# A change to a kernel

A Trainium2 kernel in Tile for eight cores. Each change is traced through the code before it is run; then its result is given, and at the end why.

## The inputs

From the reference program:

~~~python
kernel_name = 'mk_sandwich_d2_jaxref_r4_b7c72c'
~~~

The reference program's inputs, by name, type and shape, before any split over the cores:

~~~text
L0_attn_x: bfloat16 [8, 512, 512]
L0_ffn_factors: bfloat16 [8, 512, 512]
L0_ffn_bias: bfloat16 [512]
L1_attn_norm_scale: bfloat16 [512]
L1_attn_split_scale: bfloat16 [512]
L1_attn_Wq: bfloat16 [512, 512]
L1_attn_Wk: bfloat16 [128, 512]
L1_attn_Wv: bfloat16 [128, 512]
L1_attn_Wo: bfloat16 [512, 512]
L1_ffn_gate_w: bfloat16 [1408, 512]
L1_ffn_up_w: bfloat16 [1408, 512]
L1_ffn_down_w: bfloat16 [512, 1408]
L1_ffn_gate_s: bfloat16 [1408]
L1_ffn_up_s: bfloat16 [1408]
L1_ffn_down_s: bfloat16 [512]
~~~

## The kernel

This version passes the check below.

~~~python
from concourse import bass, mybir
from concourse.masks import make_identity
F32 = mybir.dt.float32
BF = mybir.dt.bfloat16
ACTF = mybir.ActivationFunctionType
OP = mybir.AluOpType
AX = mybir.AxisListType
ALL = ("core_a", "core_b", "hbm")
EPS = 1e-5
NT = 4
D = 512
def input_shard_spec():
    return {
        "L0_attn_x": (ALL, None, None),
        "L0_ffn_factors": (None, ALL, None),
        "L1_attn_Wq": (ALL, None),
        "L1_attn_Wk": (ALL, None),
        "L1_attn_Wv": (ALL, None),
        "L1_attn_Wo": (None, ALL),
        "L1_ffn_gate_w": (ALL, None),
        "L1_ffn_up_w": (ALL, None),
        "L1_ffn_down_w": (None, ALL),
        "L1_ffn_gate_s": (ALL,),
        "L1_ffn_up_s": (ALL,),
    }
def kernel(tc, ins, outs):
    nc = tc.nc
    V, S, G, T = nc.vector, nc.scalar, nc.gpsimd, nc.tensor
    RG = [list(range(8))]
    out = outs[0]
    ins = {k: v[tuple(slice(None) for _ in v.shape)] for k, v in ins.items()}
    sb_cm = tc.tile_pool(name="sb", bufs=1)
    ps_cm = tc.tile_pool(name="ps", bufs=1, space=bass.MemoryType.PSUM)
    with sb_cm as sb, ps_cm as ps:
        def acc(name):
            return ps.tile([128, 512], F32, name=name, tag="acc", bufs=6)
        def sc(name):
            return ps.tile([128, 512], F32, name=name, tag="sc", bufs=2)
        def tp(name):
            return ps.tile([128, 4, 128], BF, name=name, tag="acc", bufs=6)
        def ptile(name, shape, dt=F32, bufs=1, tag=None):
            return sb.tile(shape, dt, name=name, tag=tag or name, bufs=bufs)
        xt = ptile("xt", [128, NT, D], BF)
        for t in range(NT):
            nc.sync.dma_start(out=xt[:, t, :], in_=ins["L0_attn_x"][0, t * 128:(t + 1) * 128, :])
        fac = ptile("fac", [128, 4, D], BF)
        nc.sync.dma_start(out=fac[:], in_=ins["L0_ffn_factors"].rearrange("(a b) d e -> (b d) a e", b=2))
        vec = ptile("vec", [128, 128], BF)
        aw = ptile("aw", [128, D], BF)
        wo = ptile("wo", [128, 4, 128], BF)
        gn0 = ptile("gn0", [128, D], BF)
        gn1 = ptile("gn1", [128, D], BF)
        un0 = ptile("un0", [128, D], BF)
        un1 = ptile("un1", [128, D], BF)
        dn = ptile("dn", [128, 4, 256], BF)
        biasr = ptile("biasr", [128, D], BF)
        ident = ptile("ident", [128, 128], BF)
        make_identity(nc, ident[:])
        nhalf = ptile("nhalf", [128, 1])
        G.memset(nhalf[:], -0.5)
        phalf = ptile("phalf", [128, 2])
        G.memset(phalf[:], 0.5)
        G.memset(vec[:], 0.0)
        G.memset(aw[64:128, :], 0.0)
        G.memset(wo[:, :, 64:128], 0.0)
        G.memset(gn1[32:64, :], 0.0)
        G.memset(gn1[64:128, :], 0.0)
        G.memset(un1[32:64, :], 0.0)
        G.memset(un1[64:128, :], 0.0)
        G.memset(dn[:, :, 176:256], 0.0)
        G.memset(biasr[:], 0.0)
        nc.sync.dma_start(out=vec[0:4, :], in_=ins["L1_attn_norm_scale"].rearrange("(a b) -> a b", b=128))
        nc.sync.dma_start(out=vec[4:8, :], in_=ins["L1_attn_split_scale"].rearrange("(a b) -> a b", b=128))
        nc.sync.dma_start(out=vec[8:12, :], in_=ins["L1_ffn_down_s"].rearrange("(a b) -> a b", b=128))
        for i, nm in enumerate(("L1_ffn_gate_s", "L1_ffn_up_s")):
            nc.sync.dma_start(out=vec[12 + 2 * i:13 + 2 * i, :], in_=ins[nm][0:128].unsqueeze(0))
            nc.sync.dma_start(out=vec[13 + 2 * i:14 + 2 * i, 0:48], in_=ins[nm][128:176].unsqueeze(0))
        nc.sync.dma_start(out=biasr[0:1, :], in_=ins["L0_ffn_bias"].unsqueeze(0))
        nc.sync.dma_start(out=aw[0:64, :], in_=ins["L1_attn_Wq"][:, :])
        nc.sync.dma_start(out=aw[64:80, :], in_=ins["L1_attn_Wk"][:, :])
        nc.sync.dma_start(out=aw[80:96, :], in_=ins["L1_attn_Wv"][:, :])
        nc.sync.dma_start(out=wo[:, :, 0:64], in_=ins["L1_attn_Wo"].rearrange("(b p) h -> p b h", p=128))
        nc.sync.dma_start(out=gn0[:], in_=ins["L1_ffn_gate_w"][0:128, :])
        nc.sync.dma_start(out=gn1[0:48, :], in_=ins["L1_ffn_gate_w"][128:176, :])
        nc.sync.dma_start(out=un0[:], in_=ins["L1_ffn_up_w"][0:128, :])
        nc.sync.dma_start(out=un1[0:48, :], in_=ins["L1_ffn_up_w"][128:176, :])
        nc.sync.dma_start(out=dn[:, :, 0:176], in_=ins["L1_ffn_down_w"].rearrange("(b p) i -> p b i", p=128))
        F8 = ptile("F8", [128, 4, D], BF)
        A8 = ptile("A8", [128, 8, 4, 96], BF)
        WO8 = ptile("WO8", [128, 4, D], BF)
        GU8 = ptile("GU8", [128, 8, 4, 352], BF)
        D8 = ptile("D8", [128, 8, D], BF)
        DR8 = ptile("DR8", [128, 3, D], BF)
        OB = [ptile(f"OB{t}", [128, 8, D], BF) for t in range(NT)]
        coll = tc.collective(
            replica_groups=RG, sems=10,
            shared_outs=[F8[:], A8[:], WO8[:], GU8[:], D8[:], DR8[:]] + [o[:] for o in OB])
        cc = coll.__enter__()
        def bcast(dst, src, pat, k, sizes=None):
            inc = cc.remote_dma_broadcast_einops(dst, src, remote_sem=cc.sems[k], repeat=pat, sizes=sizes)
            cc.wait_inc(cc.sems[k], inc, acquire=[dst])
        stats = ptile("stats", [128, 6], bufs=4)
        def small(name, w=1, bufs=4):
            return sb.tile([128, w], F32, name=name, tag=name, bufs=bufs)
        def bn(src, name):
            st = sb.tile([128, 6], F32, name="st", tag="st", bufs=4)
            V.bn_stats(st[:], src)
            mv = small("mv_" + name, 2)
            V.bn_aggr(mv[:], st[:])
            return mv
        def pow_rstd(v, scale, name):
            a = small("pa_" + name)
            G.tensor_scalar(a[:], v, scale, EPS, OP.mult, OP.add)
            r = small("pr_" + name)
            G.tensor_tensor(r[:], a[:], nhalf[:], OP.pow)
            return r
        h = ptile("h", [128, NT, D], BF)
        m0 = []
        for t in range(NT):
            mv = bn(xt[:, t, :], "x")
            r = pow_rstd(mv[:, 1:2], 1.0, "x")
            V.tensor_scalar(h[:, t, :], xt[:, t, :], mv[:, 0:1], r[:], OP.subtract, OP.mult)
            m0.append(mv)
        Sp = [acc(f"S{i}") for i in range(4)]
        hT = ptile("hT", [128, 4, 512], BF)
        for t in range(NT):
            for i in range(4):
                T.matmul(Sp[i][:], lhsT=h[:, t, i * 128:(i + 1) * 128], rhs=h[:, t, :], start=(t == 0), stop=(t == NT - 1))
        for t in range(NT):
            p = tp("hTp")
            for j in range(4):
                T.transpose(p[:, j, :], h[:, t, j * 128:(j + 1) * 128], ident[:])
            V.tensor_copy(hT[:, :, t * 128:(t + 1) * 128], p[:])
        sel = ptile("sel", [128, 128], BF)
        G.memset(sel[:, 64:128], 0.0)
        V.tensor_tensor(sel[:, 0:64], ident[:, 0:64], ident[:, 64:128], OP.add)
        def center_evac(p, rows, dst, scale):
            tmp = sb.tile([128, D], BF, name="cev", tag="cev", bufs=2)
            sm = small("cevs")
            S.activation(tmp[0:rows, :], p[0:rows, :], ACTF.Copy, scale=scale, accum_out=sm[0:rows, :])
            mn = small("cevm")
            V.tensor_scalar(mn[0:rows, :], sm[0:rows, :], 1.0 / D, None, OP.mult)
            V.tensor_scalar(dst, tmp[0:rows, :], mn[0:rows, :], None, OP.subtract)
        pF = sc("pF")
        for a in range(4):
            T.matmul(pF[:], lhsT=sel[:], rhs=fac[:, a, :], start=(a == 0), stop=(a == 3))
        Fm = ptile("Fm", [64, D], BF)
        center_evac(pF, 64, Fm[:], 8.0 ** -0.5)
        bcast(F8[:], Fm[:], "R (k j) e -> S (R j) k e", 0, {"j": 16})
        vp = tp("vp")
        T.transpose(vp[:, 0, :], vec[:], ident[:])
        vT = ptile("vT", [128, 16])
        V.tensor_copy(vT[:], vp[:, 0, 0:16])
        nsT = ptile("nsT", [128, 4])
        V.tensor_tensor(nsT[:], vT[:, 0:4], vT[:, 4:8], OP.mult)
        pA = sc("pA")
        pAv = pA[:, 0:384].rearrange("p (k o) -> p k o", k=4)
        for k in range(4):
            T.matmul(pAv[:, k, :], lhsT=aw[:, k * 128:(k + 1) * 128], rhs=ident[:, 0:96], start=True, stop=True)
        Am = ptile("Am", [128, 4, 96], BF)
        V.tensor_tensor(Am[:], pAv, nsT[:].unsqueeze(2).broadcast_to((128, 4, 96)), OP.mult)
        bcast(A8[:].rearrange("p r k o -> p r (k o)"), Am[:].rearrange("p k o -> p (k o)"), "R p f -> S p R f", 1)
        pW = sc("pW")
        for b in range(4):
            T.matmul(pW[:, b * 128:(b + 1) * 128], lhsT=wo[:, b, :], rhs=ident[:], start=True, stop=True)
        Wom = ptile("Wom", [64, D], BF)
        center_evac(pW, 64, Wom[:], 1.0)
        bcast(WO8[:], Wom[:], "R (k j) e -> S (R j) k e", 2, {"j": 16})
        dg = [ptile(f"dgg{i}", [128, 128], BF) for i in range(4)]
        for i in range(4):
            V.tensor_scalar(dg[i][:], ident[:], vT[:, 12 + i:13 + i], None, OP.mult)
        GUm = ptile("GUm", [128, 4, 352], BF)
        for k in range(4):
            pg = sc("pg")
            ks = slice(k * 128, (k + 1) * 128)
            T.matmul(pg[:, 0:128], lhsT=gn0[:, ks], rhs=dg[0][:], start=True, stop=True)
            T.matmul(pg[:, 128:176], lhsT=gn1[:, ks], rhs=dg[1][:, 0:48], start=True, stop=True)
            T.matmul(pg[:, 176:304], lhsT=un0[:, ks], rhs=dg[2][:], start=True, stop=True)
            T.matmul(pg[:, 304:352], lhsT=un1[:, ks], rhs=dg[3][:, 0:48], start=True, stop=True)
            S.copy(GUm[:, k, :], pg[:, 0:352])
        bcast(GU8[:].rearrange("p r k o -> p r (k o)"), GUm[:].rearrange("p k o -> p (k o)"), "R p f -> S p R f", 3)
        dd = [ptile(f"dds{i}", [128, 128], BF) for i in range(4)]
        for i in range(4):
            V.tensor_scalar(dd[i][:], ident[:], vT[:, 8 + i:9 + i], 0.5, OP.mult, OP.mult)
        Dm = ptile("Dm", [128, D], BF)
        Drm = ptile("Drm", [48, D], BF)
        for half, (rows, dst) in enumerate(((128, Dm), (48, Drm))):
            pd = sc("pd")
            for b in range(4):
                T.matmul(pd[:, b * 128:(b + 1) * 128], lhsT=dn[:, b, half * 128:(half + 1) * 128], rhs=dd[b][:], start=True, stop=True)
            center_evac(pd, rows, dst[:], 1.0)
        bcast(D8[:], Dm[:], "R p f -> S p R f", 4)
        bcast(DR8[:], Drm[:], "R (k j) e -> S (R j) k e", 5, {"j": 16})
        AQ = ptile("AQ", [128, 4, 4, 2, 64], BF)
        AK = ptile("AK", [128, 4, 8, 16], BF)
        for k in range(4):
            V.tensor_copy(AQ[:, k], A8[:, :, k, 0:64].rearrange("p (g m) o -> p m g o", g=2))
            V.tensor_copy(AK[:, k], A8[:, :, k, 64:80])
        GR = ptile("GR", [128, 4, 2, 3, 8, 16], BF)
        for k in range(4):
            for u in range(2):
                c0 = u * 176 + 128
                G.tensor_copy(GR[:, k, u], GU8[:, :, k, c0:c0 + 48].rearrange("p r (j c) -> p j r c", j=3))
        onesr = ptile("onesr", [128, 128], BF)
        G.memset(onesr[:], 0.0)
        G.memset(onesr[0:1, :], 1.0)
        bsm = small("bsm")
        V.tensor_reduce(bsm[0:1, :], biasr[0:1, :], axis=AX.X, op=OP.add)
        bmn = small("bmn")
        V.tensor_scalar(bmn[0:1, :], bsm[0:1, :], 1.0 / D, None, OP.mult)
        V.tensor_scalar(biasr[0:1, :], biasr[0:1, :], bmn[0:1, :], None, OP.subtract)
        WT = ptile("WT", [128, 4, 512], BF)
        for i in range(4):
            nm = small("nmax")
            V.tensor_reduce(nm[:], Sp[i][:], axis=AX.X, op=OP.max, negate=True)
            P = sb.tile([128, D], BF, name="P", tag="P", bufs=2)
            Z = small("Z0")
            S.activation(P[:], Sp[i][:], ACTF.Exp, bias=nm[:], accum_out=Z[:])
            rz = small("rz0")
            V.reciprocal(rz[:], Z[:])
            dz = sb.tile([128, 128], BF, name="dz", tag="dz", bufs=2)
            V.tensor_scalar(dz[:], ident[:], rz[:], None, OP.mult)
            pw = sc("pw")
            for j in range(4):
                T.matmul(pw[:, j * 128:(j + 1) * 128], lhsT=P[:, j * 128:(j + 1) * 128], rhs=dz[:], start=True, stop=True)
            S.copy(WT[:, :, i * 128:(i + 1) * 128], pw[:].rearrange("p (j c) -> p j c", j=4))
        x1 = ptile("x1", [128, NT, D], BF)
        x2 = ptile("x2", [128, NT, D], BF)
        hin = ptile("hin", [128, NT, D], BF)
        h2T = ptile("h2T", [128, 4, 512], BF)
        qT = ptile("qT", [128, 4, 512], BF)
        kT = ptile("kT", [128, 512], BF)
        V1 = ptile("V1", [128, 4, 2, 65], BF)
        G.memset(V1[:, :, :, 64:65], 1.0)
        negM, s1 = [None] * NT, [None] * NT
        def ssq(src, bias, name):
            j = sb.tile([128, D], BF, name="junk", tag="junk", bufs=2)
            q = small("ssq_" + name)
            if bias is None:
                S.activation(j[:], src, ACTF.Square, accum_out=q[:])
            else:
                S.activation(j[:], src, ACTF.Square, bias=bias, accum_out=q[:])
            return q
        def transpose4(dst, views, eng):
            p = tp("trp")
            for k in range(4):
                T.transpose(p[:, k, :], views[k], ident[:])
            if eng == "v":
                V.tensor_copy(dst, p[:])
            else:
                S.copy(dst, p[:])
        def phase_a(t):
            ts = slice(t * 128, (t + 1) * 128)
            pc = acc("ctx")
            for j in range(4):
                T.matmul(pc[:], lhsT=hT[:, j, ts], rhs=WT[:, j, :], start=(j == 0), stop=(j == 3))
            yield 1.2
            mv = bn(pc[:], "c")
            yield 0.8
            r = pow_rstd(mv[:, 1:2], 1.0, "c")
            yield 0.9
            V.scalar_tensor_tensor(x1[:, t, :], pc[:], r[:], xt[:, t, :], OP.mult, OP.add)
            sh = ptile(f"sh{t}", [128, 1])
            G.tensor_scalar(sh[:], mv[:, 0:1], r[:], -1.0, OP.mult, OP.mult)
            nM = ptile(f"nM{t}", [128, 1])
            G.tensor_tensor(nM[:], sh[:], m0[t][:, 0:1], OP.subtract)
            s1[t] = sh
            negM[t] = nM
            yield 0.8
            q = ssq(x1[:, t, :], nM[:], "x1")
            r1 = pow_rstd(q[:], 1.0 / D, "x1")
            yield 1.6
            h1 = sb.tile([128, D], BF, name="h1", tag="h1", bufs=2)
            V.tensor_scalar(h1[:].rearrange("p (k r j) -> p r k j", k=4, j=16), x1[:, t, :].rearrange("p (r k j) -> p r k j", k=4, j=16), nM[:], r1[:], OP.add, OP.mult)
            h1v = h1[:].rearrange("p (k c) -> p k c", k=4)
            yield 0.4
            h1T = sb.tile([128, 4, 128], BF, name="h1T", tag="h1T", bufs=2)
            transpose4(h1T[:], [h1v[:, k] for k in range(4)], "s")
            yield 1.0
            pf = acc("ffn0")
            T.matmul(pf[:], lhsT=onesr[:], rhs=biasr[:], start=True, stop=False)
            for k in range(4):
                T.matmul(pf[:], lhsT=h1T[:, k, :], rhs=F8[:, k, :], start=False, stop=(k == 3))
            yield 1.3
            q = ssq(pf[:], None, "f")
            r = pow_rstd(q[:], 1.0 / D, "f")
            yield 1.6
            V.scalar_tensor_tensor(x2[:, t, :], pf[:], r[:], x1[:, t, :], OP.mult, OP.add)
            yield 0.8
            q = ssq(x2[:, t, :], nM[:], "x2")
            ua = small("ua", 2)
            G.tensor_scalar(ua[:, 0:1], q[:], 1.0 / D, None, OP.mult)
            G.tensor_scalar(ua[:, 1:2], q[:], 1.0 / D, EPS, OP.mult, OP.add)
            su = small("su", 2)
            G.tensor_tensor(su[:], ua[:], phalf[:], OP.pow)
            yield 1.8
            dn2 = small("dn2", 2)
            V.scalar_tensor_tensor(dn2[:, 0:1], su[:, 1:2], 1e-8, su[:, 0:1], OP.mult, OP.add)
            V.tensor_copy(dn2[:, 1:2], su[:, 1:2])
            rc = small("rc", 2)
            V.reciprocal(rc[:], dn2[:])
            h2 = sb.tile([128, D], BF, name="h2", tag="h2", bufs=2)
            V.tensor_scalar(h2[:], x2[:, t, :], nM[:], rc[:, 0:1], OP.add, OP.mult)
            G.tensor_scalar(hin[:, t, :], x2[:, t, :], nM[:], rc[:, 1:2], OP.add, OP.mult)
            yield 0.9
            transpose4(h2T[:, :, ts], [h2[:, k * 128:(k + 1) * 128] for k in range(4)], "v")
            yield 0.8
            pk = sc("pk")
            for k in range(4):
                T.matmul(pk[:, 0:128], lhsT=AK[:, k].rearrange("p r o -> p (r o)"), rhs=h2T[:, k, ts], start=(k == 0), stop=(k == 3))
            for k in range(4):
                T.matmul(pk[:, 128:256], lhsT=h2T[:, k, ts], rhs=A8[:, :, k, 80:96], start=(k == 0), stop=(k == 3))
            S.copy(kT[:, ts], pk[:, 0:128])
            V.tensor_copy(V1[:, t, :, 0:64], pk[:, 128:256].rearrange("p (g d) -> p g d", g=2))
            pq = sc("pq")
            for m in range(4):
                for k in range(4):
                    T.matmul(pq[:, m * 128:(m + 1) * 128], lhsT=AQ[:, k, m].rearrange("p g o -> p (g o)"), rhs=h2T[:, k, ts], start=(k == 0), stop=(k == 3))
            S.copy(qT[:, :, ts], pq[:].rearrange("p (m s) -> p m s", m=4))
        def run(gens):
            live = [[t0, i, g] for i, (t0, g) in enumerate(gens)]
            while live:
                live.sort(key=lambda e: (e[0], e[1]))
                e = live[0]
                try:
                    e[0] += next(e[2])
                except StopIteration:
                    live.remove(e)
        run([(3.4 * t, phase_a(t)) for t in range(NT)])
        def phase_b(s):
            ss = slice(s * 128, (s + 1) * 128)
            po = [acc(f"po{g}") for g in range(2)]
            prev = None
            def av(m, P2):
                for g in range(2):
                    for tb in range(4):
                        T.matmul(po[g][:, m * 65:(m + 1) * 65], lhsT=P2[g][:, tb, :], rhs=V1[:, tb, g, :], start=(tb == 0), stop=(tb == 3))
            for m in range(4):
                P2 = []
                pp = [sc("sT"), sc("sT")]
                for tb in range(4):
                    for g in range(2):
                        lo = g * 64
                        T.matmul(pp[g][:, tb * 128:(tb + 1) * 128], lhsT=kT[lo:lo + 64, tb * 128:(tb + 1) * 128], rhs=qT[lo:lo + 64, m, ss], start=True, stop=True)
                for g in range(2):
                    pe = sb.tile([128, 4, 128], BF, name="pe", tag="pe", bufs=4)
                    S.activation(pe[:], pp[g][:].rearrange("p (a b) -> p a b", a=4), ACTF.Exp, scale=0.125)
                    P2.append(pe)
                if prev is not None:
                    av(m - 1, prev)
                prev = P2
                yield 1.2
            av(3, prev)
            yield 0.5
            on = sb.tile([128, D], BF, name="on", tag="on", bufs=2)
            for g in range(2):
                pov = po[g][:, 0:260].rearrange("p (m d) -> p m d", m=4)
                rz = small("rz1", 4)
                V.reciprocal(rz[:], pov[:, :, 64])
                V.tensor_tensor(on[:].rearrange("p (k r j) -> p r k j", k=4, j=16)[:, g * 4:(g + 1) * 4], pov[:, :, 0:64].rearrange("p m (k j) -> p m k j", j=16), rz[:].unsqueeze(2).unsqueeze(3).broadcast_to((128, 4, 4, 16)), OP.mult)
            onv = on[:].rearrange("p (k c) -> p k c", k=4)
            yield 1.2
            oT = sb.tile([128, 4, 128], BF, name="oT", tag="oT", bufs=2)
            transpose4(oT[:], [onv[:, k] for k in range(4)], "v")
            yield 0.8
            py = acc("py")
            T.matmul(py[:], lhsT=ident[:], rhs=hin[:, s, :], start=True, stop=False)
            for k in range(4):
                T.matmul(py[:], lhsT=oT[:, k, :], rhs=WO8[:, k, :], start=False, stop=(k == 3))
            yield 1.4
            q = ssq(py[:], None, "y")
            r = pow_rstd(q[:], 1.0 / D, "y")
            yield 1.6
            x3 = sb.tile([128, D], BF, name="x3", tag="x3", bufs=2)
            V.scalar_tensor_tensor(x3[:], py[:], r[:], x2[:, s, :], OP.mult, OP.add)
            yield 0.8
            q = ssq(x3[:], negM[s][:], "x3")
            r = pow_rstd(q[:], 1.0 / D, "x3")
            yield 1.6
            z = sb.tile([128, D], BF, name="z", tag="z", bufs=2)
            V.tensor_scalar(z[:], x3[:], negM[s][:], r[:], OP.add, OP.mult)
            x3s = sb.tile([128, D], BF, name="x3s", tag="x3s", bufs=2)
            G.tensor_scalar(x3s[:], x3[:], s1[s][:], None, OP.add)
            yield 0.4
            zT = sb.tile([128, 4, 128], BF, name="zT", tag="zT", bufs=2)
            transpose4(zT[:], [z[:, k * 128:(k + 1) * 128] for k in range(4)], "v")
            yield 0.8
            hd = sb.tile([128, 11, 128], BF, name="hd", tag="hd", bufs=2)
            for n0, n1 in ((0, 4), (4, 8), (8, 11)):
                w = (n1 - n0) * 128
                pgu = [acc("pgate"), acc("pup")]
                for u in range(2):
                    for n in range(n0, n1):
                        for k in range(4):
                            if n < 8:
                                lw = GU8[:, n, k, u * 176:u * 176 + 128]
                            else:
                                lw = GR[:, k, u, n - 8].rearrange("p r c -> p (r c)")
                            T.matmul(pgu[u][:, (n - n0) * 128:(n - n0 + 1) * 128], lhsT=lw, rhs=zT[:, k, :], start=(k == 0), stop=(k == 3))
                    yield 0.3 * (n1 - n0)
                th = sb.tile([128, 512], BF, name="th", tag="th", bufs=2)
                S.activation(th[:, 0:w], pgu[0][:, 0:w], ACTF.Tanh, scale=0.5)
                a = sb.tile([128, 512], BF, name="a", tag="a", bufs=2)
                V.scalar_tensor_tensor(a[:, 0:w], th[:, 0:w], 1.0, pgu[1][:, 0:w], OP.add, OP.mult)
                V.tensor_tensor(hd[:, n0:n1, :], pgu[0][:, 0:w].rearrange("p (n s) -> p n s", s=128), a[:, 0:w].rearrange("p (n s) -> p n s", s=128), OP.mult)
                yield 0.01
            yield 1.0
            pz = acc("pz")
            for n in range(11):
                T.matmul(pz[:], lhsT=hd[:, n, :], rhs=(D8[:, n, :] if n < 8 else DR8[:, n - 8, :]), start=(n == 0), stop=(n == 10))
            yield 3.0
            q = ssq(pz[:], None, "z")
            r = pow_rstd(q[:], 1.0 / D, "z")
            yield 1.6
            ob = sb.tile([128, D], BF, name="ob", tag="ob", bufs=2)
            V.scalar_tensor_tensor(ob[:], pz[:], r[:], x3s[:], OP.mult, OP.add)
            yield 0.8
            bcast(OB[s][:], ob[:], "R p f -> S p R f", 6 + s)
            nc.sync.dma_start(out=out[:, ss, :].rearrange("r p f -> p r f"), in_=OB[s][:])
        run([(0, phase_b(0)), (5, phase_b(1)), (16, phase_b(2)), (28, phase_b(3))])
        coll.__exit__(None, None, None)
~~~

## The check

Each version is built for the chip and then run in the instruction-level simulator with its race detector on. The run must end, and the outputs must be finite and agree with the reference within bounds. A version can fail by a data race, a semaphore race, a deadlock, NaN or inf, wrong values, a read of memory that it has not written, or a refusal by the build. The simulator fills memory that was never written with NaN and refuses most reads of bytes that still belong to an earlier tile. Tile gives a tile its slot at its first write; tiles of one tag take their slots in the order in which the code first writes them, while other ready work may be reordered; a deadlock over slots is found when the kernel is built. The race detector takes semaphore waits and drains, with what follows from them, as order. Queue order serves between TensorE's matmuls and transposes, except in the row-tile case below; on another engine it does not order a compute instruction's write after an earlier compute instruction's read, whatever the distance. It also counts as data races, when nothing orders them, two engines on one PSUM bank and 32-partition quadrant, reads included; two matmuls from different row tiles of one tiling mode into one bank and quadrant; and two Pool instructions in which different Q7 cores both read or both write the same 16 partitions, the cores being counted from each operand's start partition. A wait on an engine's compute instruction covers its earlier compute instructions. Most reads of SBUF or PSUM bytes last written under another tensor's name are refused, padding included.

## Change 1, to the kernel above

~~~diff
--- before.py
+++ after.py
@@ -44,47 +44,44 @@
         for t in range(NT):
             nc.sync.dma_start(out=xt[:, t, :], in_=ins["L0_attn_x"][0, t * 128:(t + 1) * 128, :])
         fac = ptile("fac", [128, 4, D], BF)
-        nc.sync.dma_start(out=fac[:], in_=ins["L0_ffn_factors"].rearrange("(a b) d e -> (b d) a e", b=2))
+        for a in range(4):
+            nc.scalar.dma_start(out=fac[:, a, :], in_=ins["L0_ffn_factors"][2 * a:2 * a + 2].rearrange("b d e -> (b d) e"))
         vec = ptile("vec", [128, 128], BF)
         aw = ptile("aw", [128, D], BF)
-        wo = ptile("wo", [128, 4, 128], BF)
+        wo = ptile("wo", [128, 4, 64], BF)
         gn0 = ptile("gn0", [128, D], BF)
         gn1 = ptile("gn1", [128, D], BF)
         un0 = ptile("un0", [128, D], BF)
         un1 = ptile("un1", [128, D], BF)
-        dn = ptile("dn", [128, 4, 256], BF)
-        biasr = ptile("biasr", [128, D], BF)
+        dn = ptile("dn", [128, 4, 176], BF)
+        bb = ptile("bb", [128, D], BF)
+        warm = ptile("warm", [128, D], BF)
+        V.memset(warm[:], 0.0)
         ident = ptile("ident", [128, 128], BF)
         make_identity(nc, ident[:])
+        epst = ptile("epst", [128, 1])
+        V.memset(epst[:], EPS)
+        avg = ptile("avg", [128, 128], BF)
+        V.memset(avg[:], 1.0 / D)
+        G.memset(vec[:], 0.0)
         nhalf = ptile("nhalf", [128, 1])
         G.memset(nhalf[:], -0.5)
-        phalf = ptile("phalf", [128, 2])
-        G.memset(phalf[:], 0.5)
-        G.memset(vec[:], 0.0)
-        G.memset(aw[64:128, :], 0.0)
-        G.memset(wo[:, :, 64:128], 0.0)
-        G.memset(gn1[32:64, :], 0.0)
-        G.memset(gn1[64:128, :], 0.0)
-        G.memset(un1[32:64, :], 0.0)
-        G.memset(un1[64:128, :], 0.0)
-        G.memset(dn[:, :, 176:256], 0.0)
-        G.memset(biasr[:], 0.0)
         nc.sync.dma_start(out=vec[0:4, :], in_=ins["L1_attn_norm_scale"].rearrange("(a b) -> a b", b=128))
         nc.sync.dma_start(out=vec[4:8, :], in_=ins["L1_attn_split_scale"].rearrange("(a b) -> a b", b=128))
+        nc.sync.dma_start(out=aw[0:64, :], in_=ins["L1_attn_Wq"][:, :])
+        nc.sync.dma_start(out=aw[64:80, :], in_=ins["L1_attn_Wk"][:, :])
+        nc.sync.dma_start(out=aw[80:96, :], in_=ins["L1_attn_Wv"][:, :])
         nc.sync.dma_start(out=vec[8:12, :], in_=ins["L1_ffn_down_s"].rearrange("(a b) -> a b", b=128))
         for i, nm in enumerate(("L1_ffn_gate_s", "L1_ffn_up_s")):
             nc.sync.dma_start(out=vec[12 + 2 * i:13 + 2 * i, :], in_=ins[nm][0:128].unsqueeze(0))
             nc.sync.dma_start(out=vec[13 + 2 * i:14 + 2 * i, 0:48], in_=ins[nm][128:176].unsqueeze(0))
-        nc.sync.dma_start(out=biasr[0:1, :], in_=ins["L0_ffn_bias"].unsqueeze(0))
-        nc.sync.dma_start(out=aw[0:64, :], in_=ins["L1_attn_Wq"][:, :])
-        nc.sync.dma_start(out=aw[64:80, :], in_=ins["L1_attn_Wk"][:, :])
-        nc.sync.dma_start(out=aw[80:96, :], in_=ins["L1_attn_Wv"][:, :])
-        nc.sync.dma_start(out=wo[:, :, 0:64], in_=ins["L1_attn_Wo"].rearrange("(b p) h -> p b h", p=128))
+        nc.sync.dma_start(out=bb[:], in_=ins["L0_ffn_bias"].unsqueeze(0).broadcast_to((128, D)))
+        nc.sync.dma_start(out=wo[:], in_=ins["L1_attn_Wo"].rearrange("(b p) h -> p b h", p=128))
         nc.sync.dma_start(out=gn0[:], in_=ins["L1_ffn_gate_w"][0:128, :])
         nc.sync.dma_start(out=gn1[0:48, :], in_=ins["L1_ffn_gate_w"][128:176, :])
         nc.sync.dma_start(out=un0[:], in_=ins["L1_ffn_up_w"][0:128, :])
         nc.sync.dma_start(out=un1[0:48, :], in_=ins["L1_ffn_up_w"][128:176, :])
-        nc.sync.dma_start(out=dn[:, :, 0:176], in_=ins["L1_ffn_down_w"].rearrange("(b p) i -> p b i", p=128))
+        nc.sync.dma_start(out=dn[:], in_=ins["L1_ffn_down_w"].rearrange("(b p) i -> p b i", p=128))
         F8 = ptile("F8", [128, 4, D], BF)
         A8 = ptile("A8", [128, 8, 4, 96], BF)
         WO8 = ptile("WO8", [128, 4, D], BF)
@@ -99,7 +96,15 @@
         def bcast(dst, src, pat, k, sizes=None):
             inc = cc.remote_dma_broadcast_einops(dst, src, remote_sem=cc.sems[k], repeat=pat, sizes=sizes)
             cc.wait_inc(cc.sems[k], inc, acquire=[dst])
-        stats = ptile("stats", [128, 6], bufs=4)
+        def run(gens):
+            live = [[t0, i, g] for i, (t0, g) in enumerate(gens)]
+            while live:
+                live.sort(key=lambda e: (e[0], e[1]))
+                e = live[0]
+                try:
+                    e[0] += next(e[2])
+                except StopIteration:
+                    live.remove(e)
         def small(name, w=1, bufs=4):
             return sb.tile([128, w], F32, name=name, tag=name, bufs=bufs)
         def bn(src, name):
@@ -114,26 +119,12 @@
             r = small("pr_" + name)
             G.tensor_tensor(r[:], a[:], nhalf[:], OP.pow)
             return r
-        h = ptile("h", [128, NT, D], BF)
-        m0 = []
-        for t in range(NT):
-            mv = bn(xt[:, t, :], "x")
-            r = pow_rstd(mv[:, 1:2], 1.0, "x")
-            V.tensor_scalar(h[:, t, :], xt[:, t, :], mv[:, 0:1], r[:], OP.subtract, OP.mult)
-            m0.append(mv)
-        Sp = [acc(f"S{i}") for i in range(4)]
-        hT = ptile("hT", [128, 4, 512], BF)
-        for t in range(NT):
-            for i in range(4):
-                T.matmul(Sp[i][:], lhsT=h[:, t, i * 128:(i + 1) * 128], rhs=h[:, t, :], start=(t == 0), stop=(t == NT - 1))
-        for t in range(NT):
-            p = tp("hTp")
-            for j in range(4):
-                T.transpose(p[:, j, :], h[:, t, j * 128:(j + 1) * 128], ident[:])
-            V.tensor_copy(hT[:, :, t * 128:(t + 1) * 128], p[:])
-        sel = ptile("sel", [128, 128], BF)
-        G.memset(sel[:, 64:128], 0.0)
-        V.tensor_tensor(sel[:, 0:64], ident[:, 0:64], ident[:, 64:128], OP.add)
+        def act_pow(v, scale, bias, p, name):
+            a = small("la_" + name)
+            S.activation(a[:], v, ACTF.Ln, scale=scale, bias=bias)
+            r = small("lr_" + name)
+            S.activation(r[:], a[:], ACTF.Exp, scale=p)
+            return r
         def center_evac(p, rows, dst, scale):
             tmp = sb.tile([128, D], BF, name="cev", tag="cev", bufs=2)
             sm = small("cevs")
@@ -141,100 +132,173 @@
             mn = small("cevm")
             V.tensor_scalar(mn[0:rows, :], sm[0:rows, :], 1.0 / D, None, OP.mult)
             V.tensor_scalar(dst, tmp[0:rows, :], mn[0:rows, :], None, OP.subtract)
+        def keep_warm(n, w=512):
+            pz = sc("warmp")
+            for _ in range(n):
+                T.matmul(pz[:, 0:w], lhsT=warm[:, 0:128], rhs=warm[:, 0:w], start=True, stop=True)
+        keep_warm(9)
+        sel = ptile("sel", [128, 64], BF)
+        h = ptile("h", [128, NT, D], BF)
+        Sp = [acc(f"S{i}") for i in range(4)]
+        hT = ptile("hT", [128, 4, 512], BF)
+        m0, r0 = [], []
+        def ln0(t):
+            V.tensor_scalar(h[:, t, :], xt[:, t, :], m0[t][:, 0:1], r0[t][:], OP.subtract, OP.mult)
+            for i in range(4):
+                T.matmul(Sp[i][:], lhsT=h[:, t, i * 128:(i + 1) * 128], rhs=h[:, t, :], start=(t == 0), stop=(t == NT - 1))
+        for t in range(NT):
+            mv = bn(xt[:, t, :], "x")
+            m0.append(mv)
+            r0.append(act_pow(mv[:, 1:2], 1.0, epst[:], -0.5, "x"))
+            if t == 0:
+                V.tensor_tensor(sel[:], ident[:, 0:64], ident[:, 64:128], OP.add)
+            if t >= 1:
+                ln0(t - 1)
         pF = sc("pF")
         for a in range(4):
-            T.matmul(pF[:], lhsT=sel[:], rhs=fac[:, a, :], start=(a == 0), stop=(a == 3))
+            T.matmul(pF[0:64, :], lhsT=sel[:], rhs=fac[:, a, :], start=(a == 0), stop=(a == 3))
+        ln0(NT - 1)
         Fm = ptile("Fm", [64, D], BF)
         center_evac(pF, 64, Fm[:], 8.0 ** -0.5)
         bcast(F8[:], Fm[:], "R (k j) e -> S (R j) k e", 0, {"j": 16})
-        vp = tp("vp")
-        T.transpose(vp[:, 0, :], vec[:], ident[:])
         vT = ptile("vT", [128, 16])
-        V.tensor_copy(vT[:], vp[:, 0, 0:16])
         nsT = ptile("nsT", [128, 4])
-        V.tensor_tensor(nsT[:], vT[:, 0:4], vT[:, 4:8], OP.mult)
-        pA = sc("pA")
-        pAv = pA[:, 0:384].rearrange("p (k o) -> p k o", k=4)
-        for k in range(4):
-            T.matmul(pAv[:, k, :], lhsT=aw[:, k * 128:(k + 1) * 128], rhs=ident[:, 0:96], start=True, stop=True)
+        Am0 = ptile("Am0", [128, 4, 96], BF)
         Am = ptile("Am", [128, 4, 96], BF)
-        V.tensor_tensor(Am[:], pAv, nsT[:].unsqueeze(2).broadcast_to((128, 4, 96)), OP.mult)
-        bcast(A8[:].rearrange("p r k o -> p r (k o)"), Am[:].rearrange("p k o -> p (k o)"), "R p f -> S p R f", 1)
-        pW = sc("pW")
-        for b in range(4):
-            T.matmul(pW[:, b * 128:(b + 1) * 128], lhsT=wo[:, b, :], rhs=ident[:], start=True, stop=True)
-        Wom = ptile("Wom", [64, D], BF)
-        center_evac(pW, 64, Wom[:], 1.0)
-        bcast(WO8[:], Wom[:], "R (k j) e -> S (R j) k e", 2, {"j": 16})
-        dg = [ptile(f"dgg{i}", [128, 128], BF) for i in range(4)]
-        for i in range(4):
-            V.tensor_scalar(dg[i][:], ident[:], vT[:, 12 + i:13 + i], None, OP.mult)
-        GUm = ptile("GUm", [128, 4, 352], BF)
-        for k in range(4):
-            pg = sc("pg")
-            ks = slice(k * 128, (k + 1) * 128)
-            T.matmul(pg[:, 0:128], lhsT=gn0[:, ks], rhs=dg[0][:], start=True, stop=True)
-            T.matmul(pg[:, 128:176], lhsT=gn1[:, ks], rhs=dg[1][:, 0:48], start=True, stop=True)
-            T.matmul(pg[:, 176:304], lhsT=un0[:, ks], rhs=dg[2][:], start=True, stop=True)
-            T.matmul(pg[:, 304:352], lhsT=un1[:, ks], rhs=dg[3][:, 0:48], start=True, stop=True)
-            S.copy(GUm[:, k, :], pg[:, 0:352])
-        bcast(GU8[:].rearrange("p r k o -> p r (k o)"), GUm[:].rearrange("p k o -> p (k o)"), "R p f -> S p R f", 3)
-        dd = [ptile(f"dds{i}", [128, 128], BF) for i in range(4)]
-        for i in range(4):
-            V.tensor_scalar(dd[i][:], ident[:], vT[:, 8 + i:9 + i], 0.5, OP.mult, OP.mult)
-        Dm = ptile("Dm", [128, D], BF)
-        Drm = ptile("Drm", [48, D], BF)
-        for half, (rows, dst) in enumerate(((128, Dm), (48, Drm))):
-            pd = sc("pd")
-            for b in range(4):
-                T.matmul(pd[:, b * 128:(b + 1) * 128], lhsT=dn[:, b, half * 128:(half + 1) * 128], rhs=dd[b][:], start=True, stop=True)
-            center_evac(pd, rows, dst[:], 1.0)
-        bcast(D8[:], Dm[:], "R p f -> S p R f", 4)
-        bcast(DR8[:], Drm[:], "R (k j) e -> S (R j) k e", 5, {"j": 16})
+        WT = ptile("WT", [128, 4, 512], BF)
+        F8c = ptile("F8c", [128, 4, D], BF)
+        V1 = ptile("V1", [128, 4, 2, 65], BF)
+        G.memset(V1[:, :, :, 64:65], 1.0)
         AQ = ptile("AQ", [128, 4, 4, 2, 64], BF)
         AK = ptile("AK", [128, 4, 8, 16], BF)
-        for k in range(4):
-            V.tensor_copy(AQ[:, k], A8[:, :, k, 0:64].rearrange("p (g m) o -> p m g o", g=2))
-            V.tensor_copy(AK[:, k], A8[:, :, k, 64:80])
-        GR = ptile("GR", [128, 4, 2, 3, 8, 16], BF)
-        for k in range(4):
-            for u in range(2):
-                c0 = u * 176 + 128
-                G.tensor_copy(GR[:, k, u], GU8[:, :, k, c0:c0 + 48].rearrange("p r (j c) -> p j r c", j=3))
-        onesr = ptile("onesr", [128, 128], BF)
-        G.memset(onesr[:], 0.0)
-        G.memset(onesr[0:1, :], 1.0)
-        bsm = small("bsm")
-        V.tensor_reduce(bsm[0:1, :], biasr[0:1, :], axis=AX.X, op=OP.add)
-        bmn = small("bmn")
-        V.tensor_scalar(bmn[0:1, :], bsm[0:1, :], 1.0 / D, None, OP.mult)
-        V.tensor_scalar(biasr[0:1, :], biasr[0:1, :], bmn[0:1, :], None, OP.subtract)
-        WT = ptile("WT", [128, 4, 512], BF)
-        for i in range(4):
+        def hTt(t, eng):
+            p = tp("hTp")
+            for j in range(4):
+                T.transpose(p[:, j, :], h[:, t, j * 128:(j + 1) * 128], ident[:])
+            (V.tensor_copy if eng == "v" else S.copy)(hT[:, :, t * 128:(t + 1) * 128], p[:])
+        def gen_soft(i):
             nm = small("nmax")
             V.tensor_reduce(nm[:], Sp[i][:], axis=AX.X, op=OP.max, negate=True)
-            P = sb.tile([128, D], BF, name="P", tag="P", bufs=2)
+            yield 0.8
+            P = sb.tile([128, D], BF, name="P", tag="P", bufs=3)
             Z = small("Z0")
             S.activation(P[:], Sp[i][:], ACTF.Exp, bias=nm[:], accum_out=Z[:])
+            yield 0.8
             rz = small("rz0")
             V.reciprocal(rz[:], Z[:])
-            dz = sb.tile([128, 128], BF, name="dz", tag="dz", bufs=2)
+            dz = sb.tile([128, 128], BF, name="dz", tag="dz", bufs=3)
             V.tensor_scalar(dz[:], ident[:], rz[:], None, OP.mult)
+            yield 0.4
             pw = sc("pw")
             for j in range(4):
                 T.matmul(pw[:, j * 128:(j + 1) * 128], lhsT=P[:, j * 128:(j + 1) * 128], rhs=dz[:], start=True, stop=True)
-            S.copy(WT[:, :, i * 128:(i + 1) * 128], pw[:].rearrange("p (j c) -> p j c", j=4))
+            yield 0.6
+            (S.copy if i % 2 == 0 else V.tensor_copy)(WT[:, :, i * 128:(i + 1) * 128], pw[:].rearrange("p (j c) -> p j c", j=4))
+        def gen_hT():
+            for t in range(NT):
+                hTt(t, "v")
+                yield 1.0
+        def gen_A():
+            vp = tp("vp")
+            T.transpose(vp[:, 0, :], vec[:], ident[:])
+            yield 0.4
+            V.tensor_copy(vT[:], vp[:, 0, 0:16])
+            V.tensor_tensor(nsT[:], vT[:, 0:4], vT[:, 4:8], OP.mult)
+            pA = acc("pA")
+            pAv = pA[:, 0:384].rearrange("p (k o) -> p k o", k=4)
+            for k in range(4):
+                T.matmul(pAv[:, k, :], lhsT=aw[0:96, k * 128:(k + 1) * 128], rhs=ident[0:96, 0:96], start=True, stop=True)
+            yield 0.8
+            V.tensor_tensor(Am0[:], pAv, nsT[:].unsqueeze(2).broadcast_to((128, 4, 96)), OP.mult)
+            yield 0.8
+            pC = acc("pC")
+            for k in range(4):
+                T.matmul(pC[:, 0:96], lhsT=avg[:], rhs=Am0[:, k, :], start=(k == 0), stop=(k == 3))
+            yield 0.6
+            V.tensor_tensor(Am[:], Am0[:], pC[:, 0:96].unsqueeze(1).broadcast_to((128, 4, 96)), OP.subtract)
+            bcast(A8[:].rearrange("p r k o -> p r (k o)"), Am[:].rearrange("p k o -> p (k o)"), "R p f -> S p R f", 1)
+            yield 0.1
+        def gen_F8c():
+            pc = acc("pcF")
+            for k in range(4):
+                T.matmul(pc[:], lhsT=avg[:], rhs=F8[:, k, :], start=(k == 0), stop=(k == 3))
+            yield 1.2
+            cm = ptile("cm", [128, D], BF)
+            S.copy(cm[:], pc[:])
+            for k in range(4):
+                G.tensor_tensor(F8c[:, k, :], F8[:, k, :], cm[:], OP.subtract)
+            bs = small("bs")
+            S.activation(bb[:], bb[:], ACTF.Copy, accum_out=bs[:])
+            bm = small("bm")
+            G.tensor_scalar(bm[:], bs[:], 1.0 / D, None, OP.mult)
+            G.tensor_scalar(bb[:], bb[:], bm[:], None, OP.subtract)
+            yield 0.1
+        def gen_AQ():
+            for k in range(4):
+                G.tensor_copy(AQ[:, k], A8[:, :, k, 0:64].rearrange("p (g m) o -> p m g o", g=2))
+                G.tensor_copy(AK[:, k], A8[:, :, k, 64:80])
+                yield 0.8
+        run([(0, gen_hT()), (0.3, gen_A()), (4.0, gen_F8c())] + [(1.15 * i, gen_soft(i)) for i in range(4)])
+        def gen_wo():
+            pW = sc("pW")
+            for b in range(4):
+                T.matmul(pW[0:64, b * 128:(b + 1) * 128], lhsT=wo[:, b, :], rhs=ident[:], start=True, stop=True)
+            yield 0.6
+            Wom = ptile("Wom", [64, D], BF)
+            center_evac(pW, 64, Wom[:], 1.0)
+            bcast(WO8[:], Wom[:], "R (k j) e -> S (R j) k e", 2, {"j": 16})
+            yield 0.1
+        GR = ptile("GR", [128, 4, 2, 3, 8, 16], BF)
+        def gen_gu():
+            dg = [ptile(f"dgg{i}", [128, 128], BF) for i in range(4)]
+            for i in range(4):
+                G.tensor_scalar(dg[i][:], ident[:], vT[:, 12 + i:13 + i], None, OP.mult)
+            yield 1.0
+            GUm = ptile("GUm", [128, 4, 352], BF)
+            for k in range(4):
+                pg = sc("pg")
+                ks = slice(k * 128, (k + 1) * 128)
+                T.matmul(pg[:, 0:128], lhsT=gn0[:, ks], rhs=dg[0][:], start=True, stop=True)
+                T.matmul(pg[:, 176:304], lhsT=un0[:, ks], rhs=dg[2][:], start=True, stop=True)
+                T.matmul(pg[:, 128:176], lhsT=gn1[0:48, ks], rhs=dg[1][0:48, 0:48], start=True, stop=True)
+                T.matmul(pg[:, 304:352], lhsT=un1[0:48, ks], rhs=dg[3][0:48, 0:48], start=True, stop=True)
+                yield 0.5
+                S.copy(GUm[:, k, :], pg[:, 0:352])
+                yield 0.7
+            bcast(GU8[:].rearrange("p r k o -> p r (k o)"), GUm[:].rearrange("p k o -> p (k o)"), "R p f -> S p R f", 3)
+            yield 0.1
+        def gen_d():
+            dd = [ptile(f"dds{i}", [128, 128], BF) for i in range(4)]
+            for i in range(4):
+                G.tensor_scalar(dd[i][:], ident[:], vT[:, 8 + i:9 + i], 0.5, OP.mult, OP.mult)
+            yield 1.0
+            Dm = ptile("Dm", [128, D], BF)
+            Drm = ptile("Drm", [48, D], BF)
+            for half, (rows, dst) in enumerate(((128, Dm), (48, Drm))):
+                pd = sc("pd")
+                for b in range(4):
+                    T.matmul(pd[0:rows, b * 128:(b + 1) * 128], lhsT=dn[:, b, half * 128:half * 128 + rows], rhs=dd[b][:], start=True, stop=True)
+                yield 0.5
+                center_evac(pd, rows, dst[:], 1.0)
+                yield 0.7
+            bcast(D8[:], Dm[:], "R p f -> S p R f", 4)
+            bcast(DR8[:], Drm[:], "R (k j) e -> S (R j) k e", 5, {"j": 16})
+            yield 0.1
+        def gen_gr():
+            for k in range(4):
+                for u in range(2):
+                    c0 = u * 176 + 128
+                    G.tensor_copy(GR[:, k, u], GU8[:, :, k, c0:c0 + 48].rearrange("p r (j c) -> p j r c", j=3))
+                    yield 0.5
         x1 = ptile("x1", [128, NT, D], BF)
         x2 = ptile("x2", [128, NT, D], BF)
         hin = ptile("hin", [128, NT, D], BF)
         h2T = ptile("h2T", [128, 4, 512], BF)
         qT = ptile("qT", [128, 4, 512], BF)
         kT = ptile("kT", [128, 512], BF)
-        V1 = ptile("V1", [128, 4, 2, 65], BF)
-        G.memset(V1[:, :, :, 64:65], 1.0)
         negM, s1 = [None] * NT, [None] * NT
         def ssq(src, bias, name):
-            j = sb.tile([128, D], BF, name="junk", tag="junk", bufs=2)
+            j = sb.tile([128, D], BF, name="junk", tag="junk", bufs=3)
             q = small("ssq_" + name)
             if bias is None:
                 S.activation(j[:], src, ACTF.Square, accum_out=q[:])
@@ -249,6 +313,10 @@
                 V.tensor_copy(dst, p[:])
             else:
                 S.copy(dst, p[:])
+        def perm(ap):
+            return ap.rearrange("p (k r j) -> p r k j", k=4, j=16)
+        def unperm(ap):
+            return ap.rearrange("p (r k j) -> p r k j", k=4, j=16)
         def phase_a(t):
             ts = slice(t * 128, (t + 1) * 128)
             pc = acc("ctx")
@@ -257,9 +325,9 @@
             yield 1.2
             mv = bn(pc[:], "c")
             yield 0.8
-            r = pow_rstd(mv[:, 1:2], 1.0, "c")
-            yield 0.9
-            V.scalar_tensor_tensor(x1[:, t, :], pc[:], r[:], xt[:, t, :], OP.mult, OP.add)
+            r = act_pow(mv[:, 1:2], 1.0, epst[:], -0.5, "c")
+            yield 0.7
+            V.scalar_tensor_tensor(perm(x1[:, t, :]), unperm(pc[:]), r[:], unperm(xt[:, t, :]), OP.mult, OP.add)
             sh = ptile(f"sh{t}", [128, 1])
             G.tensor_scalar(sh[:], mv[:, 0:1], r[:], -1.0, OP.mult, OP.mult)
             nM = ptile(f"nM{t}", [128, 1])
@@ -267,42 +335,42 @@
             s1[t] = sh
             negM[t] = nM
             yield 0.8
-            q = ssq(x1[:, t, :], nM[:], "x1")
-            r1 = pow_rstd(q[:], 1.0 / D, "x1")
-            yield 1.6
-            h1 = sb.tile([128, D], BF, name="h1", tag="h1", bufs=2)
-            V.tensor_scalar(h1[:].rearrange("p (k r j) -> p r k j", k=4, j=16), x1[:, t, :].rearrange("p (r k j) -> p r k j", k=4, j=16), nM[:], r1[:], OP.add, OP.mult)
-            h1v = h1[:].rearrange("p (k c) -> p k c", k=4)
+            q1 = ssq(x1[:, t, :], nM[:], "x1")
+            h1T = sb.tile([128, 4, 128], BF, name="h1T", tag="h1T", bufs=2)
+            transpose4(h1T[:], [x1[:, t, k * 128:(k + 1) * 128] for k in range(4)], "v")
+            yield 0.9
+            sd = act_pow(q1[:], 1.0 / D, epst[:], 0.5, "s")
+            e1 = small("e1")
+            G.tensor_scalar(e1[:], q1[:], EPS / D, EPS * EPS, OP.mult, OP.add)
+            pf = acc("ffn0")
+            for k in range(4):
+                T.matmul(pf[:], lhsT=h1T[:, k, :], rhs=F8c[:, k, :], start=(k == 0), stop=False)
             yield 0.4
-            h1T = sb.tile([128, 4, 128], BF, name="h1T", tag="h1T", bufs=2)
-            transpose4(h1T[:], [h1v[:, k] for k in range(4)], "s")
-            yield 1.0
-            pf = acc("ffn0")
-            T.matmul(pf[:], lhsT=onesr[:], rhs=biasr[:], start=True, stop=False)
-            for k in range(4):
-                T.matmul(pf[:], lhsT=h1T[:, k, :], rhs=F8[:, k, :], start=False, stop=(k == 3))
-            yield 1.3
+            dv = sb.tile([128, 128], BF, name="dv", tag="dv", bufs=2)
+            V.tensor_scalar(dv[:], ident[:], sd[:], None, OP.mult)
+            T.matmul(pf[:], lhsT=dv[:], rhs=bb[:], start=False, stop=True)
+            yield 0.9
             q = ssq(pf[:], None, "f")
-            r = pow_rstd(q[:], 1.0 / D, "f")
-            yield 1.6
-            V.scalar_tensor_tensor(x2[:, t, :], pf[:], r[:], x1[:, t, :], OP.mult, OP.add)
+            r = act_pow(q[:], 1.0 / D, e1[:], -0.5, "f")
+            yield 1.4
+            V.scalar_tensor_tensor(unperm(x2[:, t, :]), unperm(pf[:]), r[:], perm(x1[:, t, :]), OP.mult, OP.add)
             yield 0.8
             q = ssq(x2[:, t, :], nM[:], "x2")
-            ua = small("ua", 2)
-            G.tensor_scalar(ua[:, 0:1], q[:], 1.0 / D, None, OP.mult)
-            G.tensor_scalar(ua[:, 1:2], q[:], 1.0 / D, EPS, OP.mult, OP.add)
+            ln = small("ln", 2)
+            S.activation(ln[:, 0:1], q[:], ACTF.Ln, scale=1.0 / D)
+            S.activation(ln[:, 1:2], q[:], ACTF.Ln, scale=1.0 / D, bias=epst[:])
             su = small("su", 2)
-            G.tensor_tensor(su[:], ua[:], phalf[:], OP.pow)
-            yield 1.8
+            S.activation(su[:], ln[:], ACTF.Exp, scale=0.5)
+            yield 1.4
             dn2 = small("dn2", 2)
             V.scalar_tensor_tensor(dn2[:, 0:1], su[:, 1:2], 1e-8, su[:, 0:1], OP.mult, OP.add)
-            V.tensor_copy(dn2[:, 1:2], su[:, 1:2])
             rc = small("rc", 2)
-            V.reciprocal(rc[:], dn2[:])
+            V.reciprocal(rc[:, 0:1], dn2[:, 0:1])
             h2 = sb.tile([128, D], BF, name="h2", tag="h2", bufs=2)
-            V.tensor_scalar(h2[:], x2[:, t, :], nM[:], rc[:, 0:1], OP.add, OP.mult)
+            V.tensor_scalar(h2[:], x2[:, t, :], rc[:, 0:1], None, OP.mult)
+            S.activation(rc[:, 1:2], ln[:, 1:2], ACTF.Exp, scale=-0.5)
             G.tensor_scalar(hin[:, t, :], x2[:, t, :], nM[:], rc[:, 1:2], OP.add, OP.mult)
-            yield 0.9
+            yield 0.6
             transpose4(h2T[:, :, ts], [h2[:, k * 128:(k + 1) * 128] for k in range(4)], "v")
             yield 0.8
             pk = sc("pk")
@@ -310,23 +378,16 @@
                 T.matmul(pk[:, 0:128], lhsT=AK[:, k].rearrange("p r o -> p (r o)"), rhs=h2T[:, k, ts], start=(k == 0), stop=(k == 3))
             for k in range(4):
                 T.matmul(pk[:, 128:256], lhsT=h2T[:, k, ts], rhs=A8[:, :, k, 80:96], start=(k == 0), stop=(k == 3))
-            S.copy(kT[:, ts], pk[:, 0:128])
-            V.tensor_copy(V1[:, t, :, 0:64], pk[:, 128:256].rearrange("p (g d) -> p g d", g=2))
             pq = sc("pq")
             for m in range(4):
                 for k in range(4):
                     T.matmul(pq[:, m * 128:(m + 1) * 128], lhsT=AQ[:, k, m].rearrange("p g o -> p (g o)"), rhs=h2T[:, k, ts], start=(k == 0), stop=(k == 3))
+            yield 0.7
+            S.copy(kT[:, ts], pk[:, 0:128])
+            S.copy(V1[:, t, :, 0:64], pk[:, 128:256].rearrange("p (g d) -> p g d", g=2))
+            yield 0.8
             S.copy(qT[:, :, ts], pq[:].rearrange("p (m s) -> p m s", m=4))
-        def run(gens):
-            live = [[t0, i, g] for i, (t0, g) in enumerate(gens)]
-            while live:
-                live.sort(key=lambda e: (e[0], e[1]))
-                e = live[0]
-                try:
-                    e[0] += next(e[2])
-                except StopIteration:
-                    live.remove(e)
-        run([(3.4 * t, phase_a(t)) for t in range(NT)])
+        run([(4.2 * t, phase_a(t)) for t in range(NT)] + [(0.5, gen_AQ()), (1.0, gen_wo()), (3.0, gen_gu()), (9.0, gen_d()), (16.0, gen_gr())])
         def phase_b(s):
             ss = slice(s * 128, (s + 1) * 128)
             po = [acc(f"po{g}") for g in range(2)]
~~~

### Trace

**1. The diff, hunk by hunk.**
- Loads: `fac` becomes four `nc.scalar` DMAs. `wo`, `dn` lose padding. `bb` replaces `biasr`. `warm`, `epst`, `avg` are new. Most memsets go.
- Helpers: `run` moves up, `act_pow` (Ln, Exp) is added, and `keep_warm` uses tag `sc`.
- Prologue: `h`, `Sp` are interleaved by `ln0`. `pF`, `pW`, `pd` write fewer partitions. Generators emit softmax, A, F8c, wo, gu, d, gr. `pA`, `pC`, `pcF` use tag `acc`.
- `phase_a`: `x1` is stored permuted, `F8c` and centred `Am` absorb the means, and `dv` carries the bias.
- Bufs: `P`, `dz`, `junk` go to 3.

**2. Does `fac` still hold the same rows?** Before, index (a b) with b=2 gave partition b*64+d, column a. Now slice `2 * a:2 * a + 2` gives b=0,1 for the same a. For a=0 rows 0,1; a=3 rows 6,7. Same content.

**3. Are unwritten bytes read once the memsets are gone?** `aw` rows 96..127 are unwritten, but the read is `aw[0:96, ...]` with `ident[0:96, 0:96]`. `gn1`, `un1` are read on `[0:48, ks]`, with `dg[1][0:48, 0:48]` and `dg[3][0:48, 0:48]`. `wo` is [128,4,64] and its DMA writes all of it. `dn[:, b, half * 128:half * 128 + rows]` is 0:128, then 128:176, all written. `vec` is still cleared, then loaded. `bb` is filled on 128 partitions by the broadcast source, and a DMA source may repeat. In PSUM, `pF[0:64]`, `pW[0:64]` and `pd[0:rows]` match the `rows` that `center_evac` reads (64, 64, 128/48). `vp[:, 0, 0:16]` was written by its transpose. `pC[:, 0:96]` is written before its read. None is open.

**4. Row tiles in `pg`.** The K=128 and K=48 matmuls both start at partition 0, so no two different row tiles of one mode meet in the bank. Each region is one start-and-stop matmul. Clearing bits over the bank harms no open group, because TensorE completes in order and none accumulates afterwards. `pA` is the same with K=96.

**5. Slots of `acc` (6).** S0..S3 take four in `ln0(0)`. By time in `run`: hTp0 at 0, vp at 0.3, vp's copy and pA at 0.7, hTp1 at 1.0, Am0 reads pA at 1.5, hTp2 at 2.0, pC at 2.3, hTp3 at 3.0, pcF at 4.0. At 1.0 the live ones are S0..S3 (S0 read by Exp at 0.8, so going), pA, hTp1. Of these, no tile's last reader needs a later `acc` tile: pA is read into `Am0`, which needs only `nsT` from vp, an earlier tile. No cycle.

**6. Slots of `sc` (2).** warmp has writers only, and releases after them. pF is read by `center_evac`. The pw tiles run 2.0–2.6, 3.15–3.75, 4.3–4.9 and 5.45–6.05. In the second run pW, pg, pd, pk and pq mix. Could pq wait on pg while pg waits on pq? pg's copy needs only its own four matmuls, already emitted. pk's and pq's copies need AK, AQ, A8 and h2T, none from a later `sc` tile. At worst there is a stall.

**7. Other rings.** `m0`, `r0` hold four tiles in rings of four. `lr_c`, `e1`, `rc` have four for four blocks. `h1T`, `dv`, `h2` have two, each last read by matmuls, transposes or its own step, which wait on no later tile of the ring.

**8. Broadcasts.** Order of emission: 0 before the run, 1 in `gen_A`, 2 in `gen_wo` at 1.6, 3 in `gen_gu` near 8.8, 4 and 5 in `gen_d` after 11. Semaphores 0..9 keep one use each. `gen_AQ` reads A8 after broadcast 1; `gen_gr` at 16 reads GU8 after 3. Every core runs the same order.

**9. Algebra of the FFN.** x1 is written through `perm`, (k r j), with the value from (r k j). F8's row is (R j) per k, so block k of x1 pairs with `F8c[:, k]`. `avg` sums F8 over 128 partitions and four k, divided by 512, so x(F − colmean) equals (x − mean)F. With pf = sd·f, q/D + eps·sd² needs eps·q1/D + eps²; `e1` is `EPS / D` times q1 plus `EPS * EPS`. It agrees. `dv` gives diag(sd)·bb, with bb centred in `gen_F8c`.

**10. Algebra of attention.** `unperm(x2)` pairs with `perm(x1)`, so x2 is in natural order. h2 drops the mean, and `Am` = Am0 − its column mean makes up for it. `hin` keeps `nM`. The sqrt values use Ln then Exp(0.5·), and `su` is [.., 2], both columns from `ln`. The Trainium skill gives an exp table generation budget of 400 ULP, far inside bf16.

**11. Is `V.scalar_tensor_tensor(perm(x1...), unperm(pc[:]), r[:], unperm(xt...))` legal?** It has one PSUM input. The patterns have three free dimensions; `perm` is [16,8],[128,4],[1,16] and does not merge. The Trainium skill's page on DVE scalar operands says the three-pattern 3-D layout `s3s3d3_tt` has no immediate, while this operation carries a scalar, so its layout may allow fewer dimensions. The earlier three-free-dimension users are `tensor_scalar` and `tensor_tensor`, not this operation. The skill does not give the layout for this operation, so the question stays open as a build risk.

**12. Other operands.** Gpsimd touches only SBUF: `F8c` uses the SBUF copy `cm`, and `dg`, `dd`, `AQ`, `AK` are SBUF. `V.tensor_tensor(Am...)` has one PSUM input, broadcast by step 0. `bias=epst[:]` and `bias=e1[:]` are [128,1] fp32. Accumulators are fp32. `S.copy` into V1 writes columns 0:64, and the memset wrote column 64.

**13. Races.** `rc[:, 1:2]` is written by ScalarE while VectorE works with `rc[:, 0:1]`; the columns are disjoint and the tracker orders tile accesses. `bb` in place goes ScalarE, then Pool, by dependency. PSUM tiles fill a bank each, and same-bank pairs of engines are serialised. All Pool operands start at partition 0, so each Q7 core keeps its own partitions.

**14. Space.** Loads and constants come to about 18112 bytes, shared outputs 80896, prologue tiles about 46336, phase_a 29184, phase_b 28160: 202688. Small tiles, 35 tags × 4 × 32 bytes plus 256, add 4736, giving about 207424 against about 212,800. It fits.

**15. Weighing.** No wrong value, unwritten read, cycle or unordered pair appears. The riskiest new access is the permuted `scalar_tensor_tensor` of step 11; if refused, the build would be the first failure. For data, the riskiest is x1's new layout, closed by `lhsT=h1T[:, k, :], rhs=F8c[:, k, :]`. The forecast is a pass, with the build refusal as the main alternative.

Verdict before the run: it passes the check (chance of passing: 66 in 100).

### Result

The version was refused by the build.

~~~text
AssertionError: scalar_tensor_tensor: out lowers to [[2048, 128], [16, 8], [128, 4], [1, 16]], which has 3 free dimensions of more than one element; the compiler back end takes at most two besides the partition dimension (contiguous dimensions merge: slice or rearrange the operand so that they do, or issue one scalar_tensor_tensor per outer index) (the compiler back end: "ScalarTensorTensor instruction requires 2D or 3D inputs")
~~~

## Trying a fix

Step 11 found this fault. The message's `[16, 8], [128, 4], [1, 16]` is `perm(x1[:, t, :])`: three unmergeable free dimensions against a limit of two. The x2 line repeats it through `unperm`. One instruction per `k` leaves two dimensions and keeps the permuted layout.

~~~diff
--- before.py
+++ after.py
@@ -328,5 +328,6 @@
             r = act_pow(mv[:, 1:2], 1.0, epst[:], -0.5, "c")
             yield 0.7
-            V.scalar_tensor_tensor(perm(x1[:, t, :]), unperm(pc[:]), r[:], unperm(xt[:, t, :]), OP.mult, OP.add)
+            for k in range(4):
+                V.scalar_tensor_tensor(perm(x1[:, t, :])[:, :, k], unperm(pc[:])[:, :, k], r[:], unperm(xt[:, t, :])[:, :, k], OP.mult, OP.add)
             sh = ptile(f"sh{t}", [128, 1])
             G.tensor_scalar(sh[:], mv[:, 0:1], r[:], -1.0, OP.mult, OP.mult)
@@ -354,5 +355,6 @@
             r = act_pow(q[:], 1.0 / D, e1[:], -0.5, "f")
             yield 1.4
-            V.scalar_tensor_tensor(unperm(x2[:, t, :]), unperm(pf[:]), r[:], perm(x1[:, t, :]), OP.mult, OP.add)
+            for k in range(4):
+                V.scalar_tensor_tensor(unperm(x2[:, t, :])[:, :, k], unperm(pf[:])[:, :, k], r[:], perm(x1[:, t, :])[:, :, k], OP.mult, OP.add)
             yield 0.8
             q = ssq(x2[:, t, :], nM[:], "x2")
~~~

Each operand becomes 8 by 16 per partition: `perm` slices merge to 128 contiguous elements and `unperm` slices keep two dimensions. Four values of `k` cover all 512 columns once. No tile or byte is added; 24 more VectorE instructions result. The main risk is a second fault that the build refusal hid, in slots, operand rules or values. The traced algebra and unchanged dependencies make a pass likely. Chance of passing: 80 in 100.

The patched version passed the check.

The pass confirms that slicing both calls per `k` closes the refusal and that no second fault shows in this check; the patched version was not run on a chip. The patch cures the fault and keeps the layout and `F8c`, at the price of 24 more VectorE instructions. One statement is wrong: "The x2 line repeats it through `unperm`". `unperm` merges to one run; the offending operand there is `perm(x1[:, t, :])`. The x2 patch was not tested alone.

## Why change 1 failed

The build's message gives the rule: on `scalar_tensor_tensor` the compiler back end takes at most two free dimensions besides the partition dimension, counted after contiguous ones merge.

Before the change both calls took plain `x1`, `x2`, `pc`, `pf` and `xt`, each one run of 512 columns. The permutation sat on the `V.tensor_scalar` that wrote `h1`, an instruction on which the same check accepted three free dimensions.

On a chip. The build refuses this version, so no program exists and nothing reaches a chip.

The trace in hindsight. Step 11 reached the place: it quoted the call, found `[16,8],[128,4],[1,16]` unmerged, and noted that earlier three-free-dimension uses were on other instructions. It then left the question as "a build risk", and step 15 forecast a pass. The printed code leaned one way: every `scalar_tensor_tensor` of the passing kernel has at most one free dimension per operand, while its permuted views go to `tensor_scalar`, `tensor_tensor` and `tensor_copy` (the `AQ` and `GR` copies, which step 11 left out of its list). Step 10 treated the x2 call only as algebra, though its `perm(x1[:, t, :])` input raises the same question. The patched version slices both calls and passes, so the trace's algebra, slot and race findings met no objection from the check.

Step 14 counts 35 small tags; with `st` there are 36. At 4 × 32 bytes each plus 256 that is 4864 bytes, so the total is 207552 rather than 207424, still below about 212,800.

To carry over. When a change moves a permuted view onto `scalar_tensor_tensor`, write out steps and counts of every operand, merge the contiguous ones, and count what is left. Three free dimensions on `tensor_scalar` or `tensor_tensor` do not show that this instruction takes them.
